# A change to a kernel

A Trainium2 kernel in raw Bass. Each change is traced through the code before it is run; then its result is given, and at the end why.

## The inputs

The reference program's inputs, by name, type and shape:

~~~text
x: float32 [12500, 128]
src: int32 [200000]
dst: int32 [200000]
edge_weight: float32 [200000]
L0_gnn_W: float32 [1, 128]
L1_gnn_W_n: float32 [4, 128, 64]
L1_gnn_a_src: float32 [4, 64]
L1_gnn_a_dst: float32 [4, 64]
L1_gnn_mlp_W1: float32 [256, 256]
L1_gnn_mlp_b1: float32 [256]
L1_gnn_mlp_W2: float32 [256, 128]
L1_gnn_mlp_b2: float32 [128]
L2_gnn_W: float32 [128, 128]
L2_gnn_b: float32 [128]
L3_gnn_We1: float32 [257, 128]
L3_gnn_be1: float32 [128]
L3_gnn_We2: float32 [128, 128]
L3_gnn_be2: float32 [128]
L3_gnn_Wu1: float32 [256, 128]
L3_gnn_bu1: float32 [128]
L3_gnn_Wu2: float32 [128, 128]
L3_gnn_bu2: float32 [128]
L3_gnn_gamma: float32 [128]
L3_gnn_beta: float32 [128]
~~~

## The kernel

This version passes the check below. Parts that the changes do not touch are left out, as marked.

~~~python
from contextlib import ExitStack
import concourse.bass as bass
from concourse import mybir
F32 = mybir.dt.float32
BF16 = mybir.dt.bfloat16
I32 = mybir.dt.int32
U8 = mybir.dt.uint8
ALU = mybir.AluOpType
ACT = mybir.ActivationFunctionType
AX = mybir.AxisListType
P = 128
N = 12500
# ... lines 13 to 16 left out
NT = -(-N // P)
NP = NT * P
NLAST = N - (NT - 1) * P
NB = 16
EB = NB * P
B = -(-E // EB)
# ... lines 23 to 25 left out
TILES = -(-E // P)
GR = -(-TILES // 4)
SIZE = [min(4, TILES - 4 * g) for g in range(GR)]
QB, BASE, REL = 64, 32, 0
# ... lines 30 to 32 left out
RING = 8
# ... lines 34 to 40 left out
def prog(nc, a, out, stop=99, debug=False):
# ... lines 42 to 59 left out
    with ExitStack() as top:
# ... lines 61 to 78 left out
        lo = sb("lo", [P, B, NB], F32, first)
        s_g = [top.enter_context(nc.semaphore(f"s_ring{i}")) for i in range(RING)]
        s_in = [top.enter_context(nc.semaphore(f"s_in{i}")) for i in range(3)]
        consts = dict(s_g=s_g, landed=[0] * RING, s_in=s_in, come=[0] * 3, iota=iota, iotap=iotap, ident=ident, ones=ones, eps=eps,
                      idx=idx, lr=lr, regs=regs, lrf=lrf, hi=hi, lo=lo, wb=wb, num=num)
        d = dict(pen=pen_d, rowpen=rowpen_d, lrrow=lrrow_d, wcol=wcol_d, x=t0_d[:, 0:F],
                 deg=deg_d, lrn=lrn_d, t1=t1_d, t2=t2_d, t3=t3_d, xp=xp_d, bd=bd_d)
        with ExitStack() as ctx:
            acc = sb("acc0", [P, 1, RANKS], F32, ctx)
            with nc.psum_tensor("hist", [NT, P], F32) as hist:
                with ExitStack() as ring:
                    rows = sb("rows0", [P, 32, 4, W0], F32, ring)
                    tables = dict(wcol=wcol_d, pen=pen_d, rowpen=rowpen_d, lrrow=lrrow_d, base=base_d, rel=rel_d, qbase=qbase_d,
                                  t0=t0_d, bd=bd_d, xp=xp_d)
                    prepare(nc, sb, acc, rows, wn, vs, consts, a, tables)
# ... lines 94 to 97 left out
                    edge_soft(nc, sb, 1, t0_d, acc, hist, dict(consts, rows=rows), d)
# ... lines 99 to 125 left out
def prepare(nc, sb, acc, rows, wn, vs, c, a, d):
    ident, iota, iotap, ones, idx, lr, regs, lrf, hi, lo, wb = (
        c[n] for n in ("ident", "iota", "iotap", "ones", "idx", "lr", "regs", "lrf", "hi", "lo", "wb"))
# ... lines 129 to 131 left out
    flat = rows[:, :, :, :].rearrange("p g t f -> p (g t) f")
    with ExitStack() as ctx:
        def s(name, shape, dt=F32):
            return sb(name, shape, dt, ctx)
# ... lines 136 to 181 left out
        def _(e):
            e.iota(ii[:, :], [[1, P]], base=0, channel_multiplier=0).then_inc(s_iota, 1)
            e.iota(ip[:, :], [[1, 1]], base=0, channel_multiplier=1).then_inc(s_iota, 1)
            for g in range(GX):
                b16, q = divmod(g, QT)
                e.wait_ge(s_idx, q + 1)
                for j in range(4):
                    t = 4 * q + j
                    e.indirect_dma_start(rows[:, g, j, 0:F], None, a["x"],
                                         bass.IndirectOffsetOnAxis(ap=idx[:, b16, t:t + 1].bitcast(I32), axis=0)
# ... lines 192 to 231 left out
        def _(e):
            e.wait_ge(s_src, 48)
            e.dma_start(wb[:, :], a["L0_gnn_W"][0:1, :].broadcast_to([P, F])).then_inc(s_x[0], 16)
# ... lines 235 to 241 left out
            for k in range(4 * QT):
                m, q = divmod(k, QT)
                e.wait_ge(s_tp, QT + k + 1)
                e.copy((wcol, hi, lo, lrf)[m][:, :, 4 * q:4 * q + 4], tp[k % 2][:, :, 0:B].rearrange("p t b -> p b t")).then_inc(s_ev, 1)
# ... lines 246 to 286 left out
        def _(e):
# ... lines 288 to 323 left out
            e.tensor_tensor_scan(cum, start, zp.broadcast_to([B, EB]), 0.0, ALU.add, ALU.max)
# ... lines 325 to 333 left out
            e.tensor_tensor(rel.rearrange("b (t e) -> b t e", e=P), ct, c0.unsqueeze(2).broadcast_to([B, NB, P]), ALU.subtract)
# ... lines 335 to 346 left out
            e.tensor_tensor(ri[:, :].rearrange("b (q j) -> b q j", j=4), bq,
                            bq[:, :, 0:1].broadcast_to([B, QT, 4]), ALU.subtract)
            e.drain().then_inc(s_made, 1)
            def score(x, n):
                e.tensor_tensor(xw[:, 0:n, :], x[:, :, 0:F], wbp.unsqueeze(1).broadcast_to([P, n, F]), ALU.mult)
# ... lines 352 to 385 left out
def edge_light(nc, sb, mode, table, acc, c, d):
    mlp = mode == "mlp"
    NR, NS, ND, NW = RING, 4, 4, 2
    PE, DVE, SP = mybir.EngineType.PE, mybir.EngineType.DVE, mybir.EngineType.SP
    NQ = NB // 4
    with ExitStack() as ctx:
        def s(name, shape, dt=F32):
            return sb(f"{name}_{mode}", shape, dt, ctx)
        def ps(name, shape):
            return ctx.enter_context(nc.psum_tensor(f"{name}_{mode}", shape, F32))
        def sem(name):
            return ctx.enter_context(nc.semaphore(f"{name}_{mode}"))
        rows = s("rows", [P, NR, 4, F])
        idx, lr, regs = c["idx"], c["lr"], c["regs"]
        S = s("S", [P, NS, 4, P])
        zb = s("zb", [P, 512], BF16)
        iop = ps("iop", [P, 2, P])
        pn = [ps(f"pn{i}", [P, 512]) for i in range(2)]
        if mlp:
# ... lines 405 to 409 left out
            pre = [ps(f"pre{i}", [P, 4, P]) for i in range(2)]
# ... lines 411 to 414 left out
        else:
# ... lines 416 to 420 left out
            pw = ps("pw", [P, 4, P])
            s_w, s_dd, s_p, s_pv = sem("s_w"), sem("s_dd"), sem("s_p"), sem("s_pv")
        s_g, landed = c["s_g"], list(c["landed"])
        s_init, s_S, s_mm, s_add = sem("s_init"), sem("s_S"), sem("s_mm"), sem("s_add")
        block = ctx.enter_context(nc.Block(no_gpsimd_drain=True))
        def gathered(g):
            return s_g[g % NR], landed[g % NR] + 16 * sum(SIZE[k] for k in range(g % NR, g + 1, NR))
# ... lines 428 to 430 left out
        def _(e):
            if not mlp:
                a, wt = c["a"], c["w"]
                row = lambda n, k: a[n].rearrange("(o f) -> o f", o=1).broadcast_to([k, F])
# ... lines 435 to 450 left out
            e.dma_start(crowb[:, :], c["crow"].broadcast_to([P, F])).then_inc(s_base, 16)
            e.dma_start(w[:, :, :].rearrange("p b t -> p (b t)"), d["wcol"]).then_inc(s_base, 16)
            for g in range(GR):
                b, q = divmod(g, NQ)
                if q == 0:
                    if b >= NW:
                        e.wait_ge(s_ex, (b - NW + 1) * NQ)
                    e.dma_start(lrb[:, b % NW, :], d["lrrow"][b:b + 1, :].broadcast_to([P, EB])).then_inc(s_edge[b % NW], 16)
                    r0 = load_values(nc, SP, regs[BASE:BASE + 1, b * NB:(b + 1) * NB], N)
                if g >= ND:
                    e.wait_ge(s_ex, g - ND + 1)
                for j in range(SIZE[g]):
                    e.dma_start(dw[:, g % ND, j, :], d["dst"][bass.ds(r0[4 * q + j], P), :]).then_inc(s_dw[g % ND], 16)
        @block.gpsimd
        def _(e):
            for g in range(GR):
                if g >= NR:
                    e.wait_ge(s_mm, g - NR + 1)
                b, q = divmod(g, NQ)
                for j in range(SIZE[g]):
                    t = 4 * q + j
                    e.indirect_dma_start(rows[:, g % NR, j, :], None, table,
                                         bass.IndirectOffsetOnAxis(ap=idx[:, b, t:t + 1].bitcast(I32), axis=0)
                                         ).then_inc(s_g[g % NR], 16)
        if mlp:
            @block.scalar
            def _(e):
                for g in range(GR):
                    e.wait_ge(s_pre, g + 1)
                    v = rows[:, g % NR, 0:SIZE[g], :]
                    e.activation(v, v, ACT.Gelu).then_inc(s_gelu, 1)
        @block.tensor
        def _(e):
# ... lines 484 to 503 left out
            def place(g, r0):
                if g >= 2:
                    e.wait_ge(s_add, g - 1)
                e.matmul(pn[g % 2][:, :], zb[:, 0:P], zb[:, :], start=True, stop=False)
# ... lines 508 to 513 left out
                for j in range(SIZE[g]):
                    last = e.matmul(pn[g % 2][:, bass.ds(r0[j], P)], rows[:, g % NR, j, :], S[:, g % NS, j, :],
# ... lines 516 to 520 left out
            for i in range(GR + lag):
                g = i - lag
                if mlp and i + 1 < GR:
# ... lines 524 to 527 left out
                if q == 0:
                    r0 = load_values(nc, PE, regs[REL:REL + 1, b * NB:(b + 1) * NB], 3 * P)
                place(g, r0[4 * q:4 * q + 4])
        @block.vector
        def _(e):
            e.tensor_copy(iop[:, 0, :], c["iota"][:, :])
            if mlp:
                e.wait_ge(s_base, 32)
                e.tensor_copy(iop[:, 1, :], crowb[:, :])
            e.memset(zb[:, :], 0.0)
            e.drain().then_inc(s_init, 1)
            if not mlp:
                wt = c["w"]
                e.wait_ge(s_w, 16 * 14)
                e.tensor_copy(be9[:, :], be2[:, :].broadcast_to([P, 9]))
# ... lines 543 to 596 left out
            def hot(g):
# ... lines 598 to 601 left out
                e.tensor_tensor(S[:, g % NS, 0:n, :], iop[:, 0, :].unsqueeze(1).broadcast_to([P, n, P]),
                                lr[:, b, 4 * q:4 * q + n].unsqueeze(2).broadcast_to([P, n, P]),
                                ALU.is_equal).then_inc(s_S, 1)
            def finish(g):
# ... lines 606 to 608 left out
                for j in range(SIZE[g]):
                    t = 4 * q + j
                    e.scalar_tensor_tensor(rows[:, g % NR, j, :], iop[:, 1, :], w[:, b, t:t + 1], rows[:, g % NR, j, :],
# ... lines 612 to 614 left out
                v = rows[:, g % NR, 0:SIZE[g], :]
                e.tensor_tensor(v, v, pre[g % 2][:, 0:SIZE[g], :], ALU.add).then_inc(s_pre, 1)
            def add(g, r0):
                e.drain()
                e.wait_ge(s_mm, g + 1)
                w = acc[:, 1, bass.ds(r0, 4 * P)]
                e.tensor_tensor(w, w, pn[g % 2][:, :], ALU.add).then_inc(s_add, 1)
            lag = 2 if mlp else 1
            if mlp:
                spread(0)
                spread(1)
            hot(0)
            for i in range(GR + lag):
                if i + 1 < GR:
                    hot(i + 1)
                if mlp and i < GR:
                    finish(i)
                if mlp and i + 2 < GR:
                    spread(i + 2)
                g = i - lag
                if g < 0:
                    continue
                if g % 16 == 0:
                    most = min(16, GR - g)
                    r0 = load_values(nc, DVE, regs[QB:QB + 1, g:g + most], N)
                add(g, r0[g % 16])
            e.drain()
    for g in range(GR):
        c["landed"][g % NR] += 16 * SIZE[g]
CHAIN = ("score", "scoreT", "scan1", "row1", "scanI", "col1", "scan2", "row2", "scanJ", "col2", "scan3", "exp",
         "sum1", "row3", "scanT", "col3", "sum2", "row4", "scanK", "col4", "norm", "wT", "wc")
def edge_soft(nc, sb, heads, table, acc, hist, c, d):
    gat = heads > 1
    GB, last_sizes = (8, [7]) if gat else (16, [8, 8, 8, 5, 5, 5])
    TB = 4 * GB
    sizes = [GB] * ((GR - sum(last_sizes)) // GB) + last_sizes
    NBAT = len(sizes)
    first = [sum(sizes[:b]) for b in range(NBAT)]
    batch = [b for b in range(NBAT) for _ in range(sizes[b])]
    assert len(batch) == GR
    blocks = 2 if gat else 1
    wid = H * DH if gat else F
# ... lines 657 to 662 stand in the diff
    PE, DVE, SP = mybir.EngineType.PE, mybir.EngineType.DVE, mybir.EngineType.SP
    ident, ones, idx, lr, regs = c["ident"], c["ones"], c["idx"], c["lr"] if heads > 1 else c["lrf"], c["regs"]
    with ExitStack() as ctx:
        def s(name, shape, dt=F32):
            return sb(f"{name}_h{heads}", shape, dt, ctx)
        def ps(name, shape):
            return ctx.enter_context(nc.psum_tensor(f"{name}_h{heads}", shape, F32))
        def sem(name):
            return ctx.enter_context(nc.semaphore(f"{name}_h{heads}"))
        rows = s("rows", [P, NR, 4, width]) if gat else c["rows"]
        early = 0 if gat else GX
        S = s("S", [P, NS, 4, P])
        zb = s("zb", [P, 512], BF16)
        pen = s("pen", [P, 2, P + 1])
        cap = s("cap", [P, P + 1])
        sc = s("sc", [P, TB, heads])
        f, g1, wr = s("f", [P, P]), s("g1", [P, P]), s("wr", [P, P])
        col = s("col", [P, 1])
        alpha = s("alpha", [P, blocks])
        wc = s("wc", [P, 2, TB * heads])
        al = s("al", [1, heads])
        line = s("line", [1, TB * heads])
        class Line:
            def __init__(self, n):
                k = n + 1
                self.k = k
                self.R, self.I, self.RB, self.J, self.T, self.cap = (
                    s(f"{x}{n}", [1, heads * k]) for x in ("R", "I", "RB", "J", "T", "cr"))
                self.pen = [s(f"rp{n}_{i}", [1, 2, heads, k]) for i in range(2)]
            def part(self, x, i, j):
                return x[:, :].rearrange("o (h k) -> o h k", h=heads)[:, :, i:j]
        sized = {n: Line(n) for n in sorted(set(count), reverse=True)}
# ... lines 695 to 705 stand in the diff
            ST = s("ST", [P, 2, 4, P], BF16)
            ex = ps("ex", [P, TB, 3, H])
            dn, dinv, gout = c["dn"], c["dinv"], c["gout"]
            s_dn, s_sq = sem("s_dn"), sem("s_sq")
# ... lines 710 to 716 stand in the diff
            cnt, ne, cum, local, pos, away, node, ntri = (s(n, [NT, P]) for n in
                                                          ("cnt", "ne", "cum", "local", "pos", "away", "node", "ntri"))
            lrh, off = s("lrh", [NT, P], BF16), s("off", [NT, 2])
            nump = ps("np", [P, 512])
            s_ho, s_hm, s_num, s_off, s_lrn = (sem(n) for n in ("s_ho", "s_hm", "s_num", "s_off", "s_lrn"))
        s_gb = [sem(f"s_gb{i}") for i in range(2)]
        s_pen = [sem(f"s_pen{i}") for i in range(2)]
        s_init, s_chain, s_S, s_sca, s_mm, s_add = (sem(n) for n in ("s_init", "s_chain", "s_S", "s_sca", "s_mm", "s_add"))
        block = ctx.enter_context(nc.Block(no_gpsimd_drain=True))
        def at(b, name):
            return b * len(CHAIN) + CHAIN.index(name) + 1
        def signal(b):
            return c["s_g"][b - NBAT] if NBAT - b < len(last_sizes) else s_gb[b % 2]
        def landed(b):
            if NBAT - b < len(last_sizes):
                return signal(b), c["landed"][b - NBAT] + 16 * fetched[b]
            own = [fetched[k] if gat else max(0, fetched[k] - max(0, 4 * GX - 4 * first[k])) for k in range(b % 2, b + 1, 2)]
            return signal(b), 16 * sum(own)
        def own_tiles(g):
            return 1 if gat else 0
        def stages(i):
            b = 0 if i < 0 else batch[i] + 1 if i < GR else NBAT
            if b == NBAT:
                return []
            span = min(STEPS, sizes[b - 1] if b else STEPS)
            k = i - (first[b] - span)
            return [(b, step) for step in range(k * STEPS // span, (k + 1) * STEPS // span)] if k >= 0 else []
        def counted(i):
            return [] if gat or i < 0 else [g for g in ((2 * i, 2 * i + 1) if i < HEAD else (i + HEAD,)) if g < GR]
        @block.sync
        def _(e):
            for b in range(NBAT):
                n, have, t0 = count[b], fetched[b], 4 * first[b]
                if gat:
                    for k in range(0, have, LB):
                        m = (t0 + k) // LB
                        many = min(LB, have - k)
                        if m >= 2:
                            e.wait_ge(s_st, (m - 1) * LB // 4)
                        e.dma_start(lrb[:, m % 2, :], d["lrrow"].rearrange("(o b) e -> o (b e)", o=1)[:, m * LB * P:(m + 1) * LB * P]
                                    .broadcast_to([P, LB * P])).then_inc(s_lrb[m % 2], 16)
                        if k == 0 and b >= 2:
                            e.wait_ge(s_ex, first[b - 1])
                        r0 = load_values(nc, SP, regs[BASE:BASE + 1, m * LB:m * LB + many], N)
                        for t in range(many):
                            e.dma_start(dw[:, b % 2, k + t, :], d["xp"][bass.ds(r0[t], P), F:F + 3 * H // 2]).then_inc(s_dw[m % 4], 16)
                if b >= 2:
                    e.wait_ge(s_chain, at(b - 2, "norm"))
                for h in range(heads):
                    e.dma_start(pen[h:n * heads:heads, b % 2, :], d["pen"][t0:t0 + n, :]).then_inc(s_pen[b % 2], 16)
                if b == 0 or n < TB:
                    e.wait_ge(s_init, 1)
                for k in range(2):
                    for h in range(heads):
# ... lines 771 to 773 left out
                if gat and b == 1:
                    e.dma_start(dn[:, :, :], d["xp"][0:NP, F + 6:F + 8].rearrange("(t p) k -> p t k", p=P)).then_inc(s_dn, 16)
            if hist is not None:
# ... lines 777 to 780 left out
        def _(e):
            for g in range(early, GR):
                if g >= NR:
                    e.wait_ge(s_mm, g - NR + 1)
                for j in range(SIZE[g]):
                    b16, t = divmod(4 * g + j, NB)
                    e.indirect_dma_start(rows[:, g % NR, j, :], None, table,
                                         bass.IndirectOffsetOnAxis(ap=idx[:, b16, t:t + 1].bitcast(I32), axis=0)
                                         ).then_inc(signal(batch[g]), 16)
        @block.scalar
        def _(e):
            def caps(b):
                R, L = count[b] * heads, lines[b]
                e.wait_ge(s_pen[b % 2], 16 * 3 * heads * (b // 2 + 1))
                if b > 0:
                    e.wait_ge(s_chain, at(b - 1, "norm"))
                e.activation(cap[0:R, :], pen[0:R, b % 2, :], ACT.Relu)
                e.activation(L.cap[:, :], row_pen(b)[:, 0, :, :].rearrange("o h k -> o (h k)"), ACT.Relu)
            def exps(b):
                R = count[b] * heads
                e.wait_ge(s_chain, at(b, "scan3"))
                e.activation(al[:, :], al[:, :], ACT.Exp)
                e.activation(wr[0:R, :], wr[0:R, :], ACT.Exp)
                e.drain().then_inc(s_chain, 1)
            def weights(b):
                R = count[b] * heads
                e.wait_ge(s_chain, at(b, "wT"))
                e.copy(wc[:, b % 2, 0:R], wp[:, b % 2, 0:R])
                e.drain().then_inc(s_chain, 1)
            def scale(g):
                b = batch[g]
                if g == first[b]:
                    e.wait_ge(s_chain, at(b, "wc"))
                for j in range(SIZE[g] - own_tiles(g)):
                    t = 4 * (g - first[b]) + j
                    for h in range(heads):
                        v = rows[:, g % NR, j, h * DH:(h + 1) * DH] if gat else rows[:, g % NR, j, 0:F]
                        last = e.activation(v, v, ACT.Copy, scale=wc[:, b % 2, t * heads + h:t * heads + h + 1])
                last.then_inc(s_sca, 1)
            for i in range(-STEPS, GR):
                if gat and i == ROOT:
                    e.wait_ge(s_dn, 16)
                    e.activation(dinv[:, :], dn[:, :, 0], ACT.Sqrt, bias=ones[:, 0:1]).then_inc(s_sq, 1)
                for b, step in stages(i):
                    if step == 0:
                        caps(b)
                    if step == 0 and b == 0 and not gat:
                        e.wait_ge(s_init, 1)
                        for k in range(0, RANKS, 512):
                            n = min(512, RANKS - k)
                            last = e.copy(acc[:, 0, k:k + n], zb[:, 0:n])
# ... lines 832 to 836 left out
                if 0 <= i + 1 < GR:
                    scale(i + 1)
        @block.tensor
        def _(e):
            e.wait_ge(s_init, 1)
            if hist is not None:
                e.matmul(hist[:, :], zb[:, 0:NT], zb[:, 0:P], start=True, stop=False)
            def turn(b, after, out, x):
                e.wait_ge(s_chain, at(b, after))
                n = x.shape[0]
                e.transpose(out, x, ident[0:n, 0:n]).then_inc(s_chain, 1)
            def chain_mid(b, step):
                n = count[b] * heads
                entries = lines[b].I[:, 0:n] if not gat else line[:, 0:n]
                later = lines[b].J[:, 1:n + 1] if not gat else line[:, 0:n]
                if step == 0:
                    turn(b, "score", scT[0:n, :], sc[:, :, :].rearrange("p t h -> p (t h)")[:, 0:n])
                if step == 1:
                    turn(b, "scanI", cp[0:n, :], entries)
                if step == 2:
                    turn(b, "scanJ", cp[0:n, :], later)
                if step == 3:
                    turn(b, "sum1", rp[:, 0:n], f[0:n, P - 1:P])
                if step == 4:
                    turn(b, "sum2", rp[:, 0:n], g1[0:n, 0:1])
                if step == 5:
                    turn(b, "norm", wp[:, b % 2, 0:n], wr[0:n, :])
            def chain_end(b, step):
                n = count[b] * heads
                if step == 0:
                    turn(b, "scan1", rp[:, 0:n], f[0:n, P - 1:P])
                if step == 1:
                    turn(b, "scan2", rp[:, 0:n], g1[0:n, 0:1])
                if step == 3:
                    turn(b, "scanT", cp[0:n, :], lines[b].T[:, 0:n] if not gat else line[:, 0:n])
                if step == 4:
                    e.wait_ge(s_chain, at(b, "scanK"))
                    if not gat:
                        e.matmul(ap, ones[0:1, :], al[:, :], start=True, stop=True)
                    else:
                        for k in range(2):
                            e.matmul(ap[k * DH:(k + 1) * DH, :], ones[0:1, 0:DH], al[:, k:heads:2], start=True, stop=True)
                    turn(b, "scanK", cp[0:n, :], lines[b].J[:, 1:n + 1] if not gat else line[:, 0:n])
            def expand(g):
                b = batch[g]
                if g == first[b] and b > 0:
                    e.wait_ge(s_chain, at(b - 1, "score"))
                m = 4 * g // LB
                if 4 * g % LB == 0:
                    e.wait_ge(s_dw[m % 4], 16 * sum(min(LB, TILES - k * LB) for k in range(m % 4, m + 1, 4)))
                e.wait_ge(s_st, g + 1)
                for j in range(SIZE[g]):
                    t = 4 * (g - first[b]) + j
                    last = e.matmul(ex[:, t, :, :].rearrange("p k h -> p (k h)"), ST[:, g % 2, j, :], dw[:, b % 2, t, :].bitcast(BF16),
# ... lines 891 to 900 stand in the diff
                    e.wait_ge(s_scv, g + 1)
# ... lines 902 to 915 stand in the diff
                e.wait_ge(s_num, 1)
                last = cum[:, P - 1:P]
                e.matmul(nump[0:1, 0:NT], last, ntri[:, 0:NT], start=True, stop=True)
                e.matmul(nump[0:NT, P:P + 1], ntri[:, 0:NT], last, start=True, stop=True)
                e.matmul(nump[0:NT, P + 1:P + 2], ones[0:NT, 0:NT], last, start=True, stop=True).then_inc(s_off, 1)
                e.wait_ge(s_num, 3)
                for k, t in enumerate((cnt, pos, node)):
                    last = e.transpose(nump[:, P + 8 + k * NT:P + 8 + (k + 1) * NT], t[:, :], ident[0:NT, 0:NT])
                last.then_inc(s_off, 1)
            for i in range(-AHEAD if gat else -STEPS, GR):
                todo = stages(i)
                for g in counted(i - 1):
                    tally(g)
                if i >= 0:
                    if i % 4 == 0:
                        most = min(16, TILES - 4 * i)
                        r0 = load_values(nc, PE, regs[REL:REL + 1, 4 * i:4 * i + most], 3 * P)
                    clear(i)
                    for j in range(min(2, SIZE[i])):
                        place(i, j, r0[4 * (i % 4) + j])
                for k, (b, step) in enumerate(todo):
                    chain_mid(b, step)
                    if k < len(todo) - 1:
                        chain_end(b, step)
                if i >= 0:
                    for j in range(2, SIZE[i]):
                        place(i, j, r0[4 * (i % 4) + j])
                for b, step in todo[-1:]:
                    chain_end(b, step)
                if hist is not None and i == NUMBER:
                    number()
                if gat and i + AHEAD < GR:
                    expand(i + AHEAD)
        @block.vector
        def _(e):
            e.tensor_copy(iop[:, 0:P], c["iota"][:, :])
            e.tensor_copy(iop[:, P:P + 1], c["iotap"][:, 0:1])
            e.memset(zb[:, :], 0.0)
            if gat:
                e.memset(acc[:, :, :], 0.0)
            e.memset(whole.I[:, :], -BIG)
            e.memset(whole.T[:, :], 0.0)
            for L in sized.values():
                e.memset(L.RB[:, :], -BIG)
                for t in L.pen:
                    e.memset(t[:, :, :, :], -BIG)
            e.drain().then_inc(s_init, 1)
            def from_row(L, x, i, n):
                return e.tensor_copy(L.part(x, i, i + n), rp[:, 0:n * heads].rearrange("o (t h) -> o h t", h=heads))
            def to_line(L, x, i, n, last):
                if not gat:
                    return last
                e.drain()
                return e.tensor_copy(line[:, 0:n * heads].rearrange("o (t h) -> o h t", h=heads), L.part(x, i, i + n))
            def forward(L, out, x, bound, start, op):
                return e.tensor_tensor_scan(out[:, :], bound, x[:, :], start, ALU.min, op)
            def backward(L, b, out, x):
                return e.tensor_tensor_scan(out[:, ::-1], row_pen(b)[:, 1, :, :].rearrange("o h k -> o (h k)")[:, ::-1],
                                            x[:, ::-1], -BIG, ALU.min, ALU.max)
            def scan_back(b, out, x, start):
                n = count[b] * heads
                return e.tensor_tensor_scan(out[0:n, ::-1], pen[0:n, b % 2, P:0:-1], x[0:n, ::-1], start, ALU.min, ALU.max)
            def chain_first(b, step):
                n, L = count[b], lines[b]
                old, k0 = lines[b - 1], count[b - 1]
                m = n * heads
                if step == 0:
                    sg, ng = landed(b)
                    if ng > 0:
                        e.wait_ge(sg, ng)
                    if not gat and b == GX // GB and GX % GB:
                        e.wait_ge(c["s_g"][GX // 4], 16 * 4 * (GX % 4))
                        x = rows[:, GB:GX, :, :].rearrange("p g t f -> p (g t) f")
                        n0 = 4 * (GX - GB)
                        e.tensor_tensor(xw[:, 0:n0, :], x[:, :, 0:F], c["wb"][:, :].unsqueeze(1).broadcast_to([P, n0, F]), ALU.mult)
                        e.drain()
                        e.tensor_reduce(x[:, :, F:F + 1], xw[:, 0:n0, :], AX.X, ALU.add)
                        e.drain()
                    ng = -(-fetched[b] // 4)
                    u = first[b] % NR
                    assert not gat or u + ng <= NR
                    sw = rows[:, u:min(NR, u + ng), :, wid:wid + heads]
                    sv = sc[:, 0:4 * ng, :].rearrange("p (g t) h -> p g t h", t=4)
                    if not gat:
                        last = e.tensor_copy(sv[:, 0:min(ng, NR - u)], sw)
                        if u + ng > NR:
                            last = e.tensor_copy(sv[:, NR - u:ng], rows[:, 0:u + ng - NR, :, wid:wid + heads])
                        last.then_inc(s_chain, 1)
                    else:
                        at0 = 4 * first[b]
                        e.tensor_copy(idx[:, :, :].rearrange("p b t -> p (b t)")[:, at0:at0 + 4 * ng].bitcast(I32)
                                      .rearrange("p (g t) -> p g t", t=4), rows[:, u:u + ng, :, W1 - 1])
                        e.wait_ge(s_ex, first[b] + sizes[b])
                        e.tensor_reduce(sc[:, 0:4 * ng, :], ex[:, 0:4 * ng, :, :].rearrange("p t k h -> p t h k"), AX.X, ALU.add)
                        e.drain()
                        e.tensor_tensor(sv, sv, sw, ALU.add)
                        e.drain()
                        e.scalar_tensor_tensor(sv, sv, 0.2, sv, ALU.mult, ALU.max).then_inc(s_chain, 1)
                if step == 1:
                    e.wait_ge(s_chain, at(b, "row1"))
                    if b == 0:
                        e.tensor_copy(L.part(L.R, 0, 1), L.part(L.I, L.k - 1, L.k))
                    else:
                        e.tensor_copy(L.part(L.R, 0, 1), old.part(old.I, k0, k0 + 1))
                    from_row(L, L.R, 1, n)
                    e.drain()
                    last = forward(L, L.I, L.R, row_pen(b)[:, 0, :, :].rearrange("o h k -> o (h k)"), -BIG, ALU.max)
                    to_line(L, L.I, 0, n, last).then_inc(s_chain, 1)
                if step == 2:
                    e.wait_ge(s_chain, at(b, "row2"))
# ... lines 1026 to 1033 left out
                    to_line(L, L.J, 1, n, last).then_inc(s_chain, 1)
                if step == 3:
                    e.wait_ge(s_chain, at(b, "exp"))
                    e.tensor_tensor_scan(f[0:m, :], cap[0:m, 0:P], wr[0:m, :], 0.0, ALU.min, ALU.add).then_inc(s_chain, 1)
                if step == 4:
                    e.wait_ge(s_chain, at(b, "col3"))
# ... lines 1040 to 1043 left out
                    scan_back(b, g1, f, -BIG).then_inc(s_chain, 1)
                if step == 5:
                    e.wait_ge(s_chain, at(b, "col4"))
# ... lines 1047 to 1053 left out
                    e.tensor_tensor(wr[0:m, :], wr[0:m, :], g1[0:m, :], ALU.mult).then_inc(s_chain, 1)
            def chain_second(b, step):
                n, L = count[b], lines[b]
                old, k0 = lines[b - 1], count[b - 1]
                m = n * heads
                if step == 0:
                    e.wait_ge(s_pen[b % 2], 16 * 3 * heads * (b // 2 + 1))
                    e.wait_ge(s_chain, at(b, "scoreT"))
                    e.tensor_tensor_scan(f[0:m, :], pen[0:m, b % 2, 0:P], scT[0:m, :], -BIG, ALU.min, ALU.max
                                         ).then_inc(s_chain, 1)
                if step == 1:
                    e.wait_ge(s_chain, at(b, "col1"))
# ... lines 1066 to 1069 left out
                    scan_back(b, g1, f, -BIG).then_inc(s_chain, 1)
                if step == 2:
                    e.wait_ge(s_chain, at(b, "col2"))
                    e.tensor_copy(col[0:m, :], cp[0:m, :])
                    e.drain()
                    scan_back(b, g1, f, col[0:m, 0:1])
                    e.drain()
                    e.tensor_tensor(wr[0:m, :], scT[0:m, :], g1[0:m, :], ALU.subtract).then_inc(s_chain, 1)
                if step == 3:
                    e.wait_ge(s_chain, at(b, "row3"))
                    before = L.part(L.T, L.k - 1, L.k) if b == 0 else old.part(old.T, k0, k0 + 1)
                    e.tensor_tensor(L.part(L.R, 0, 1).rearrange("o h k -> o (h k)"), before.rearrange("o h k -> o (h k)"),
                                    al[:, :], ALU.mult)
                    from_row(L, L.R, 1, n)
                    e.drain()
                    last = forward(L, L.T, L.R, L.cap[:, :], 0.0, ALU.add)
                    if gat:
                        to_line(L, L.T, 0, n, last).then_inc(s_chain, 1)
                    else:
                        last.then_inc(s_chain, 1)
                if step == 4:
                    e.wait_ge(s_chain, at(b, "row4"))
                    from_row(L, L.RB, 0, n)
                    e.drain()
                    backward(L, b, L.J, L.RB)
                    e.drain()
                    e.reciprocal(al[:, :], L.part(L.J, 0, 1).rearrange("o h k -> o (h k)"))
                    e.drain()
                    last = e.tensor_tensor(al[:, :], al[:, :], L.part(L.R, 0, 1).rearrange("o h k -> o (h k)"), ALU.mult)
                    to_line(L, L.J, 1, n, last).then_inc(s_chain, 1)
            def hot(g):
                if g >= NS:
                    e.wait_ge(s_mm, g - NS + 1)
                n = SIZE[g]
                b16, t = divmod(4 * g, NB)
                e.tensor_tensor(S[:, g % NS, 0:n, :], iop[:, 0:P].unsqueeze(1).broadcast_to([P, n, P]),
                                lr[:, b16, t:t + n].unsqueeze(2).broadcast_to([P, n, P]),
                                ALU.is_equal).then_inc(s_S, 1)
# ... lines 1108 to 1118 stand in the diff
                e.tensor_scalar(ntri[:, :], c["iota"][0:NT, :], c["iotap"][0:NT, 0:1], None, ALU.is_gt)
                e.tensor_scalar(node[:, :], c["iotap"][0:NT, 0:1].broadcast_to([NT, P]), float(P), None, ALU.mult)
                e.wait_ge(s_hm, GR + 1)
                e.tensor_copy(cnt[:, :], hist[:, :])
                e.drain()
                e.tensor_scalar(ne[:, :], cnt[:, :], 1.0, None, ALU.min)
                e.tensor_tensor(node[:, :], node[:, :], c["iota"][0:NT, :], ALU.add)
                e.drain()
                e.tensor_tensor_scan(cum[:, :], ne[:, :], ne[:, :], 0.0, ALU.add, ALU.max)
                e.drain().then_inc(s_num, 1)
                e.tensor_tensor(local[:, :], cum[:, :], ne[:, :], ALU.mult)
                e.drain()
                e.tensor_scalar(lrh[:, :], local[:, :], -1.0, None, ALU.add)
                e.drain().then_inc(s_num, 1)
                e.wait_ge(s_off, 1)
                e.tensor_copy(n["rb"][:, :], nump[0:1, 0:NT])
                e.tensor_copy(off[:, :], nump[0:NT, P:P + 2])
                e.drain()
                e.tensor_scalar(pos[:, :], cum[:, :], off[:, 0:1], None, ALU.add)
                e.drain()
                e.tensor_tensor(away[:, :], node[:, :], pos[:, :], ALU.subtract)
                e.drain()
                e.tensor_scalar(away[:, :], away[:, :], off[:, 1:2], None, ALU.add)
                e.tensor_scalar(pos[:, :], pos[:, :], -1.0, None, ALU.add)
                e.drain()
                e.tensor_tensor(pos[:, :], pos[:, :], away[:, :], ALU.subtract)
                e.drain()
                e.tensor_tensor(pos[:, :], pos[:, :], ne[:, :], ALU.mult)
                e.drain()
                e.tensor_tensor(pos[:, :], pos[:, :], away[:, :], ALU.add)
                e.drain().then_inc(s_num, 1)
                e.wait_ge(s_off, 2)
                for k, x in enumerate(("degn", "grank", "gnode")):
                    e.tensor_copy(n[x][:, :], nump[:, P + 8 + k * NT:P + 8 + (k + 1) * NT])
            def scale(g):
                b = batch[g]
                if g == first[b]:
                    e.wait_ge(s_chain, at(b, "wc"))
                for j in range(SIZE[g] - own_tiles(g), SIZE[g]):
                    t = 4 * (g - first[b]) + j
                    v = rows[:, g % NR, j, 0:H * DH].rearrange("p (h d) -> p h d", h=H)
                    w = wp[:, b % 2, t * heads:(t + 1) * heads].unsqueeze(2).broadcast_to([P, H, DH])
                    last = e.tensor_tensor(v, v, w, ALU.mult)
                last.then_inc(s_scv, 1)
            def spread(g):
                m = 4 * g // LB
                if 4 * g % LB == 0:
                    e.wait_ge(s_lrb[m % 2], 16 * (m // 2 + 1))
                if g >= 2:
                    e.wait_ge(s_ex, g - 1)
                n = SIZE[g]
                k = 4 * g % LB * P
                e.tensor_tensor(ST[:, g % 2, 0:n, :].rearrange("p t e -> p (t e)"), lrb[:, m % 2, k:k + n * P],
                                iop[:, P:P + 1].broadcast_to([P, n * P]), ALU.is_equal).then_inc(s_st, 1)
            def add(g, r0):
                e.drain()
                e.wait_ge(s_mm, g + 1)
                if g == 0 and not gat:
                    e.wait_ge(s_zero, 1)
                if g == first[batch[g]]:
                    v = acc[:, :, bass.ds(r0, 1)]
# ... lines 1180 to 1192 stand in the diff
                for b, step in todo[:-1]:
                    chain_first(b, step)
                    chain_second(b, step)
                for b, step in todo[-1:]:
                    chain_first(b, step)
                if gat and 0 <= i + 1 < GR:
                    hot(i + 1)
                for b, step in todo[-1:]:
                    chain_second(b, step)
                if not gat and 0 <= i + 1 < GR:
                    hot(i + 1)
                for g in counted(i):
                    halves(g)
                if hist is not None and i == NUMBER:
                    number()
                if gat and i == ROOT + 4:
                    e.wait_ge(s_sq, 1)
                    e.tensor_copy(gout[:, :], dn[:, :, 1])
                    e.reciprocal(dinv[:, :], dinv[:, :])
                if gat and 0 <= i + 1 < GR:
                    scale(i + 1)
                if gat and 0 <= i + 1 + AHEAD < GR:
                    spread(i + 1 + AHEAD)
            e.drain()
UNITS = -(-NT // 4)
def unit(u):
    return 4 * u, min(4, NT - 4 * u)
def moments(e, y, st, mv, n):
    for j in range(n):
        e.bn_stats(st[:, j, :], y[:, j, :])
    e.drain()
    for j in range(n):
        last = e.bn_aggr(mv[:, j, :], st[:, j, :])
    return last
def scalars(e, dev, mv, rs, nm):
    e.reciprocal(rs, dev)
    e.drain()
    return e.scalar_tensor_tensor(nm, mv, -1.0, rs, ALU.mult, ALU.mult)
def node0(nc, sb, acc, wn, vs, c, a, d):
    ACTE = mybir.EngineType.Activation
    ident = c["ident"]
    with ExitStack() as ctx:
        def s(name, shape, dt=F32):
            return sb(f"n0_{name}", shape, dt, ctx)
        def ps(name, shape):
            return ctx.enter_context(nc.psum_tensor(f"n0_{name}", shape, F32))
# ... lines 1239 to 1252 left out
        pa, pe, pt = ps("pa", U4), ps("pe", U4), ps("pt", U4)
        ph = ps("ph", [P, 4, 512])
# ... lines 1255 to 1263 left out
        def load_lr(e, u):
            t, n = unit(u)
            e.dma_start(lr[u % 3][:, 0:n * P], d["lrn"].rearrange("(o t) p -> o (t p)", o=1)[:, t * P:(t + n) * P]
                        .broadcast_to([P, n * P])).then_inc(s_in[u % 3], 16)
# ... lines 1268 to 1288 left out
        def _(e):
            for u in range(UNITS):
                t, n = unit(u)
                e.wait_ge(s_row, u + 1)
                for j in range(n):
                    e.indirect_dma_start(d["xp"], bass.IndirectOffsetOnAxis(ap=grank[:, t + j:t + j + 1], axis=0),
# ... lines 1295 to 1344 left out
        def _(e):
            e.activation(warm[:, :], c["eps"][:, :], ACT.Sqrt, bias=c["eps"][:, 0:1])
            def window(u):
                t, n = unit(u)
                r0 = load_values(nc, ACTE, rb[:, t:t + n], N)
                if u >= 2:
                    e.wait_ge(s_A, u - 1)
                for j in range(n):
                    last = e.copy(win[u % 2][:, j, :], acc[:, 0, bass.ds(r0[j], P)])
# ... lines 1354 to 1392 left out
        def _(e):
# ... lines 1394 to 1419 left out
            def scores(u):
# ... lines 1421 to 1425 left out
                e.tensor_copy(o[:, 0:n, W1 - 1:W1], grank[:, t:t + n].unsqueeze(2))
                xo = xs[u % NX]
                e.tensor_copy(xo[:, 0:n, F + 6:F + 7], degn[:, t:t + n].unsqueeze(2))
                e.tensor_copy(xo[:, 0:n, F + 7:F + 8], gnode[:, t:t + n].unsqueeze(2))
# ... lines 1430 to 1451 left out
def node1(nc, sb, big, dn, dinv, gout, c, a, d):
    ident = c["ident"]
    with ExitStack() as ctx:
        def s(name, shape, dt=F32):
            return sb(f"n1_{name}", shape, dt, ctx)
        def ps(name, shape):
            return ctx.enter_context(nc.psum_tensor(f"n1_{name}", shape, F32))
# ... lines 1459 to 1469 left out
        ph = [ps(f"ph{i}", [P, 2, 4 * P]) for i in range(2)]
        po = [ps(f"po{i}", U4) for i in range(2)]
        pt = [ps(f"pt{i}", U4) for i in range(2)]
# ... lines 1473 to 1483 left out
        def _(e):
# ... lines 1485 to 1488 left out
            e.dma_start(b2[:, :], a["L1_gnn_mlp_b2"].rearrange("(o f) -> o f", o=1).broadcast_to([P, F])).then_inc(s_w2, 16)
# ... lines 1490 to 1589 left out
        def _(e):
            e.wait_ge(s_w2, 32)
            def settle(u):
# ... lines 1593 to 1597 left out
                e.tensor_tensor(y[u % 2][:, 0:n, :], x, b2[:, :].unsqueeze(1).broadcast_to([P, n, F]), ALU.add)
# ... lines 1599 to 1608 left out
            def weigh(u):
# ... lines 1610 to 1614 left out
                e.tensor_tensor(t2[u % 2][:, 0:n, :], big[:, 0, t * P:(t + n) * P].rearrange("p (t f) -> p t f", f=F),
                                dinv[:, t:t + n].unsqueeze(2).broadcast_to([P, n, F]), ALU.mult).then_inc(s_t2, 1)
# ... lines 1617 to 1633 left out
def node2(nc, sb, big, dinv, w, c, a, d):
    ident = c["ident"]
    with ExitStack() as ctx:
        def s(name, shape, dt=F32):
            return sb(f"n2_{name}", shape, dt, ctx)
        def ps(name, shape):
            return ctx.enter_context(nc.psum_tensor(f"n2_{name}", shape, F32))
# ... lines 1641 to 1647 left out
        pa, pt = [ps(f"pa{i}", U4) for i in range(2)], [ps(f"pt{i}", U4) for i in range(2)]
        pga, pgb = [ps(f"pga{i}", U4) for i in range(2)], [ps(f"pgb{i}", U4) for i in range(2)]
# ... lines 1650 to 1777 left out
        def _(e):
# ... lines 1779 to 1792 left out
            def shift(u):
# ... lines 1794 to 1796 left out
                e.tensor_tensor(v, v, w["bet"][:, :].unsqueeze(1).broadcast_to([P, n, F]), ALU.add)
            def fill(u):
# ... lines 1799 to 1802 left out
                e.tensor_tensor(tb[u % 2][:, 0:n, :], pgb[u % 2][:, 0:n, :], w["be"][:, :].unsqueeze(1).broadcast_to([P, n, F]),
# ... lines 1804 to 1812 left out
def node3(nc, sb, big, gout, w, c, a, d, out):
    ident = c["ident"]
    with ExitStack() as ctx:
        def s(name, shape, dt=F32):
            return sb(f"n3_{name}", shape, dt, ctx)
        def ps(name, shape):
            return ctx.enter_context(nc.psum_tensor(f"n3_{name}", shape, F32))
# ... lines 1820 to 1828 left out
        pt, pu, po = ([ps(f"{x}{i}", [P, 4 * P]) for i in range(2)] for x in ("pt", "pu", "po"))
# ... lines 1830 to 1862 left out
        def _(e):
            for u in range(UNITS):
                t, n = unit(u)
                e.wait_ge(s_res, u + 1)
                for j in range(n):
                    e.indirect_dma_start(out, bass.IndirectOffsetOnAxis(ap=gout[:, t + j:t + j + 1], axis=0),
# ... lines 1869 to 1956 left out
        def _(e):
# ... lines 1958 to 1970 left out
            def second(u):
# ... lines 1972 to 1978 left out
                e.tensor_tensor(v1, v1, w["gam"][:, :].unsqueeze(1).broadcast_to(bc), ALU.mult)
# ... lines 1980 to 2027 left out
def kernel(**inputs):
# ... lines 2029 to 2040 left out
    at = np.ascontiguousarray(np.transpose(np.stack([np.asarray(inputs["L1_gnn_a_src"]),
                                                     np.asarray(inputs["L1_gnn_a_dst"])]), (2, 0, 1)))
    arrays["in_aT"] = at
    a["aT"] = nc.dram_tensor("in_aT", at.shape, F32, kind="ExternalInput").ap()
# ... lines 2045 to 2048 left out
~~~

## The check

Each version is built for the chip and then run in the instruction-level simulator with its race detector on. The run must end, and the outputs must be finite and agree with the reference within bounds. A version can fail by a data race, a semaphore race, a deadlock, NaN or inf, wrong values, a read of memory that it has not written, or a refusal by the build. The simulator fills memory that was never written with NaN and refuses most reads of bytes that still belong to an earlier tile.

## Change 1, to the kernel above

~~~diff
--- before.py
+++ after.py
@@ -657,6 +657,7 @@
     width = W1 if gat else W0
     NR, NS, LB = 2 * GB, 2 if gat else 4, 8
     AHEAD = NR - 2
+    NPN, LAG, NH = (2, 1, 2) if gat else (4, 3, 4)
     STEPS, ROOT = 6, 28
     count = [TB if gat else min(4 * n, TILES - 4 * f) for f, n in zip(first, sizes)]
     fetched = [min(4 * n, TILES - 4 * f) for f, n in zip(first, sizes)]
@@ -695,11 +696,11 @@
         whole, lines = sized[TB], [sized[n] for n in count]
         def row_pen(b):
             return lines[b].pen[b % 2]
-        pn = [ps(f"pn{i}", [P, blocks, 512]) for i in range(2)]
+        pn = [ps(f"pn{i}", [P, blocks, 512]) for i in range(NPN)]
         iop = ps("iop", [P, P + 1])
         small = ps("small", [P, 512])
         scT, rp, cp, ap = small[:, 0:P], small[0:1, P:2 * P], small[:, 2 * P:2 * P + 1], small[:, 2 * P + 8:2 * P + 8 + blocks]
-        wp = ps("wp", [P, 2, TB * heads])
+        wp = ps("wp", [P, 2, TB * heads]) if gat else small[:, 272:272 + 2 * TB].rearrange("p (k t) -> p k t", k=2)
         if gat:
             lrb = s("lrb", [P, 2, LB * P], U8)
             dw = s("dw", [P, 2, TB, 3 * H // 2])
@@ -710,7 +711,7 @@
             s_lrb, s_dw = [sem(f"s_lrb{i}") for i in range(2)], [sem(f"s_dw{i}") for i in range(4)]
             s_st, s_ex, s_scv = sem("s_st"), sem("s_ex"), sem("s_scv")
         else:
-            ho, lo = s("ho", [P, 2, 4, NT], BF16), s("lo1", [P, 2, 4, P], BF16)
+            ho, lo = s("ho", [P, NH, 4, NT], BF16), s("lo1", [P, NH, 4, P], BF16)
             xw = s("xw", [P, 4 * (GX - GB), F])
             s_zero = sem("s_zero")
             HEAD, NUMBER = 44, GR - sum(last_sizes)
@@ -891,10 +892,10 @@
                                     start=True, stop=True)
                 last.then_inc(s_ex, 1)
             def clear(g):
-                if g >= 2:
-                    e.wait_ge(s_add, g - 1)
+                if g >= NPN:
+                    e.wait_ge(s_add, g - NPN + 1)
                 for k in range(blocks):
-                    e.matmul(pn[g % 2][:, k, :], zb[:, 0:P], zb[:, :], start=True, stop=False)
+                    e.matmul(pn[g % NPN][:, k, :], zb[:, 0:P], zb[:, :], start=True, stop=False)
                 e.wait_ge(s_S, g + 1)
                 e.wait_ge(s_sca, g + 1)
                 if gat:
@@ -902,14 +903,14 @@
             def place(g, j, r0):
                 last_tile = j == SIZE[g] - 1
                 for k in range(blocks):
-                    last = e.matmul(pn[g % 2][:, k, bass.ds(r0, P)], rows[:, g % NR, j, k * P:(k + 1) * P],
+                    last = e.matmul(pn[g % NPN][:, k, bass.ds(r0, P)], rows[:, g % NR, j, k * P:(k + 1) * P],
                                     S[:, g % NS, j, :], start=False, stop=last_tile)
                 if last_tile:
                     last.then_inc(s_mm, 1)
             def tally(g):
                 e.wait_ge(s_ho, g + 1)
                 for j in range(SIZE[g]):
-                    last = e.matmul(hist[:, :], ho[:, g % 2, j, :], lo[:, g % 2, j, :], start=False, stop=False)
+                    last = e.matmul(hist[:, :], ho[:, g % NH, j, :], lo[:, g % NH, j, :], start=False, stop=False)
                 last.then_inc(s_hm, 1)
             def number():
                 e.matmul(hist[:, :], zb[:, 0:NT], zb[:, 0:P], start=False, stop=True).then_inc(s_hm, 1)
@@ -1108,11 +1109,11 @@
             def halves(g):
                 n = SIZE[g]
                 b16, t = divmod(4 * g, NB)
-                if g >= 2:
-                    e.wait_ge(s_hm, g - 1)
-                e.tensor_tensor(ho[:, g % 2, 0:n, :], iop[:, 0:NT].unsqueeze(1).broadcast_to([P, n, NT]),
+                if g >= NH:
+                    e.wait_ge(s_hm, g - NH + 1)
+                e.tensor_tensor(ho[:, g % NH, 0:n, :], iop[:, 0:NT].unsqueeze(1).broadcast_to([P, n, NT]),
                                 c["hi"][:, b16, t:t + n].unsqueeze(2).broadcast_to([P, n, NT]), ALU.is_equal)
-                e.tensor_tensor(lo[:, g % 2, 0:n, :], iop[:, 0:P].unsqueeze(1).broadcast_to([P, n, P]),
+                e.tensor_tensor(lo[:, g % NH, 0:n, :], iop[:, 0:P].unsqueeze(1).broadcast_to([P, n, P]),
                                 c["lo"][:, b16, t:t + n].unsqueeze(2).broadcast_to([P, n, P]), ALU.is_equal).then_inc(s_ho, 1)
             def number():
                 n = c["num"]
@@ -1180,13 +1181,13 @@
                     e.tensor_tensor(v, v, alpha[:, :].unsqueeze(2), ALU.mult)
                     e.drain()
                 w = acc[:, :, bass.ds(r0, 4 * P)]
-                e.tensor_tensor(w, w, pn[g % 2][:, :, :], ALU.add).then_inc(s_add, 1)
+                e.tensor_tensor(w, w, pn[g % NPN][:, :, :], ALU.add).then_inc(s_add, 1)
             if gat:
                 spread(0)
-            for i in range(-AHEAD if gat else -STEPS, GR + 1):
+            for i in range(-AHEAD if gat else -STEPS, GR + LAG):
                 todo = stages(i)
-                if i >= 1:
-                    g = i - 1
+                if i >= LAG:
+                    g = i - LAG
                     if g % 16 == 0:
                         r0 = load_values(nc, DVE, regs[QB:QB + 1, g:min(g + 16, GR)], N)
                     add(g, r0[g % 16])
~~~

### Trace

1. The hunks in order.
   - Constants: `NPN, LAG, NH` become (2, 1, 2) with gat and (4, 3, 4) without it.
   - `pn`: `NPN` tensors. Without gat, `wp` becomes columns 272:400 of `small`.
   - `ho`, `lo`: `NH` slots instead of 2.
   - PE `clear`/`place`: `pn[g % NPN]`, wait `s_add >= g - NPN + 1`.
   - PE `tally`, DVE `halves`: slot `g % NH`, wait `s_hm >= g - NH + 1`.
   - DVE `add` and its loop: it runs to `GR + LAG`, and `add(i - LAG)` moves two trips later without gat.

2. PSUM space without gat. `hist` is [98, 128] fp32, 512 bytes in one bank. `pn` takes 4 banks of 2048 bytes, `iop` 516 bytes in one, `small` one and `np` one. Even at a bank each this is 1+4+1+1+1 = 8 banks, the PSUM size in the Trainium skill's PSUM page. `ex` is gat only. With gat nothing changes. The count fits.

3. `wp` layout. `TB` is 64 and heads is 1, so 2*64 = 128 columns, 272 to 399. `scT` has 0:128, `rp` 128:256, `cp` 256, `ap` 264. No bytes overlap. The transposes are fp32 and `.rearrange("p (k t) -> p k t", k=2)` keeps unit step inside a half. The writer is `turn(b, "norm", wp[:, b % 2, 0:n], ...)` and the reader is `weights(b)`, under the same name.

4. SBUF growth: `ho` gains 2*4*98*2 = 1568 bytes and `lo1` gains 2*4*128*2 = 2048, in all 3616 per partition. The total cannot be formed from the printed lines, and the growth is small.

5. `pn` reuse. `clear(4)` waits `s_add >= 1`, so add(0) has read slot 0. `clear(5)` waits 2. At the last, `clear(GR-1)` waits `GR-4`, which is add(GR-5), the same slot. Slots 0 to 3 have no previous user in this block. Closed by the wait.

6. Can the later add deadlock? add(g-4) stands in DVE trip g-1, and PE reaches `clear(g)` in trip g. DVE trip g-1 itself needs `s_mm >= g-3`, from PE trip g-4. `hot(i+1)` needs `s_mm >= i-2`, from PE trip i-3. Neither points forward. DVE trips GR, GR+1, GR+2 add GR-3, GR-2, GR-1, so every tile is added. At `g % 16 == 0` the registers are loaded for the following sixteen adds, still in order.

7. `ho`/`lo` slots. halves(4) waits `s_hm >= 1`, tally(0). In DVE trip i, halves(2i+1) waits 2i-2, satisfied by tally(2i-3), which PE does at the start of trip i-1. At i = 44 the group is 88, following 87. The slot overwritten is g-4, which that wait covers.

8. `alpha` has one buffer. The printed read is `e.tensor_tensor(v, v, alpha[:, :].unsqueeze(2), ALU.mult)` at the first tile of a batch, now in DVE trip first[b]+3. The lines that write it are left out. If that is step 5, the next write is in trip first[b+1]-1, no sooner than first[b]+4 with size 5. The read precedes it on the same queue with an `e.drain()` right behind it, which orders the two, so the printed distances give no fault.

9. Does the later add remove an order that the chain used? `s_chain` is one counter raised by DVE, PE and ACT. The end of `CHAIN` is norm (DVE), wT (PE), wc (ACT), then score of b+1 (DVE). Score without gat waits only for the gathers: `sg, ng = landed(b)`, then a copy with `.then_inc(s_chain, 1)`. So what puts wT(b) before score(b+1)? PE does `chain_mid` step 5 of b in trip first[b]-1, before its last two places, so the `s_mm` of tile first[b]-1 carries it. The Trainium skill's TensorE page states that matmuls complete in program order. DVE thus needs `s_mm >= first[b]` before score(b+1).

10. Sizes 16: step 0 of b+1 is in trip first[b+1]-6 = first[b]+10. The new add there is first[b]+7, which waits `s_mm >= first[b]+8`. Covered. Sizes 8: the trip is first[b]+2, the add is first[b]-1, and the wait is `s_mm >= first[b]`. Exactly covered.

11. Sizes 5, the first two of the last three batches: span = min(6, 5) = 5, so step 0 of b+1 is in trip first[b]. Before the change the add was first[b]-1, waiting `s_mm >= first[b]`: covered. Now it is first[b]-3, waiting `s_mm >= first[b]-2`. PE reaches that in trip first[b]-3, two trips before wT(b).

12. Could another DVE wait supply the order? In trip first[b]-1, steps 4 and 5 run; norm is raised after waiting col4(b), which precedes wT(b). Then `hot(first[b])` waits `s_mm >= first[b]-3`. `counted(i)` is empty since i+44 exceeds GR, and `number()` ran at `GR - 39`, ahead of these batches. The gathers wait `s_mm >= g-31`, at most far behind first[b]. None covers wT(b).

13. Consequence. After norm(b) the counter holds at(b, "norm"). PE's wT(b) and DVE's score(b+1) may each bring it to at(b, "wT"). ACT in `weights(b)` has `e.wait_ge(s_chain, at(b, "wT"))`, which either one meets. If score arrives first, ACT reads `wp` before or during the transpose. That is a semaphore race, with a data race behind it.

14. The shared bank otherwise. PE's next write to `small` waits at(b+1, "score"), a value that needs wc(b) too, and DVE's next read of `scT` waits scoreT. ACT's read of `wp` is thus alone in the bank, apart from step 13.

15. Forecast: space, slots and trip counts hold. The lost order between wT(b) and score(b+1) in the five-group batches stands out, and it exists on every schedule as an unordered pair of increments below a wait. A semaphore race is the likely report, with the `wp` data race second.

Verdict before the run: it fails with a semaphore race (chance of passing: 22 in 100).

### Result

The version failed with a semaphore race.

~~~text
SemaphoreRace: DVE (I-29733) increments semaphore 138:s_chain_h1 from 598 to 599 and is not ordered after Activation (I-7464)'s wait for it >= 597, which can be met by PE (I-22200) (incremented it to 597) and also by this update: on hardware the wait may pass after either.
~~~

## Trying a fix

Steps 9 to 13 found this fault. CHAIN has 23 names: PE's 597 is at(25, "wT"), ACT waits for it in `weights(25)`, and DVE's 599 is at(26, "score"). The score needs its own wait on batch 25; `wc` orders it after both increments.

~~~diff
--- before.py
+++ after.py
@@ -982,4 +982,6 @@
                 m = n * heads
                 if step == 0:
+                    if not gat and b > 0:
+                        e.wait_ge(s_chain, at(b - 1, "wc"))
                     sg, ng = landed(b)
                     if ng > 0:
~~~

ACT raises `wc` only after its wait for `wT`, so waiting for `wc` places the next score after both, whatever LAG is. The new risk is a deadlock. In the tightest case DVE waits in trip first[b-1], while PE and ACT reach those increments in trip first[b-1]-1 and need only earlier DVE trips. No space is added. The left-out writer of `alpha` and the SBUF total remain the main doubts. Chance of passing: 87 in 100.

The patched version passed the check.

The run confirms the patched order, though the version was not run on a chip. The patch cures the fault but adds more order than needed. A DVE wait for `wT` would order the score after the increments that Activation's wait counts. Waiting for `wc` gives up overlap of the next score with `e.copy(wc[:, b % 2, 0:R], wp[:, b % 2, 0:R])`. The two doubts, the `alpha` writer and the SBUF total, rested on left-out lines; the check found nothing there.

## Why change 1 failed

For a wait for at least a count, an increment that it did not count is safe if it is ordered after the wait, or after the increments that the wait counted. The next score had neither order. Before the change `add(first[b]-1)` supplied the second, through its wait on `s_mm`.

By the code, Activation could copy `wp` before the transpose lands. `wp` now lies in `small`, and the Trainium skill's PSUM page makes a simultaneous access to one bank and quadrant a collision. On a chip the copy could return wrong weights; this was not run.

The trace in hindsight. The forecast was right. Step 11 decided it, and step 13 named the Activation wait.

Step 12 has one slip: "in trip first[b]-1, steps 4 and 5 run". That holds when the preceding batch has five groups. For the first five-group batch the preceding size is 8 and `span` is 6, so only step 5 runs in that trip; step 4 ran in `first[b]-2`. The finding stands.

Step 8 rested on left-out lines for the write of `alpha`, and said so. The patched version keeps `LAG` 3, the `wp` slice and the deeper rings, so the space, ring waits and trip counts of steps 2 to 7 passed the check. The `wp` data race that step 13 put behind the semaphore race was not reported by a run; by the code the same added wait closes it.

To carry over. When a step that holds a wait is delayed by more trips, list which increments of a counter shared by several engines were ordered only through its wait, and recount the distance for the shortest batch, where the next chain starts soonest.
